# A change to a kernel

A Trainium2 kernel in Tile for eight cores. Each change is traced through the code before it is run; then its result is given, and at the end why.

## The kernel

This version passes the check below.

~~~python
import numpy as np
import concourse.bass as bass
import concourse.tile as tile
from concourse import mybir
AF = mybir.ActivationFunctionType
ALU = mybir.AluOpType
AX = mybir.AxisListType
F32 = mybir.dt.float32
F16 = mybir.dt.float16
BF16 = mybir.dt.bfloat16
I32 = mybir.dt.int32
U32 = mybir.dt.uint32
U16 = mybir.dt.uint16
def input_shard_spec():
    return {"x": (("core_a", "core_b", "hbm"), None, None, None)}
LAYOUT16 = {}
LAYOUT32 = {}
def _consts():
    p = np.arange(128)
    c = p % 32
    b = p // 32
    eye32 = (c[:, None] == c[None, :]).astype(np.float32)
    parts16 = []
    def add16(name, a):
        a = np.asarray(a, np.float32).reshape(128, -1)
        off = sum(q.shape[1] for q in parts16)
        LAYOUT16[name] = (off, a.shape[1])
        parts16.append(a)
    vl = np.zeros((128, 64))
    vh = np.zeros((128, 64))
    for h2 in range(64):
        vl[2 * h2, h2] = vl[2 * h2 + 1, h2] = 0.5
        vh[2 * h2, h2], vh[2 * h2 + 1, h2] = -0.5, 0.5
    add16("VL", vl)
    add16("VH", vh)
    add16("ID", np.eye(128))
    sgn = np.array([[1, -1, -1, 1], [1, -1, 1, -1], [1, 1, -1, -1], [1, 1, 1, 1]], np.float32)
    m1 = np.zeros((128, 128))
    for pb in range(4):
        for pos in range(4):
            for ch in range(32):
                m1[32 * pb + ch, 32 * pos + ch] = 0.5 * sgn[pos, pb]
    add16("M1", m1)
    m3 = np.zeros((128, 4, 128))
    for g in range(4):
        for pos in range(4):
            for ch in range(32):
                m3[32 * g + ch, g, 32 * pos + ch] = 0.5
    add16("M3", m3)
    sel = np.zeros((128, 2, 64))
    for pos in range(4):
        i, j = pos // 2, pos % 2
        for ch in range(32):
            sel[32 * pos + ch, i, 32 * j + ch] = 1
    add16("SEL", sel)
    ca = np.zeros((128, 128))
    ca[p % 32 == 0] = 1
    ca[p % 32 == 1] = 4096
    add16("CA", ca)
    add16("CB", np.full((128, 128), 4096.0))
    add16("CC", np.ones((128, 128)))
    add16("RB", np.full((128, 512), -3072.0))
    add16("RC", np.tile(np.arange(512) / 512.0, (128, 1)))
    k16 = np.concatenate(parts16, 1).astype(np.float16)
    parts32 = []
    def add32(name, a):
        a = np.asarray(a, np.float32).reshape(128, -1)
        off = sum(q.shape[1] for q in parts32)
        LAYOUT32[name] = (off, a.shape[1])
        parts32.append(a)
    add32("A", 0.25 * eye32)
    add32("B", 0.5 * eye32 * (b[:, None] == 0))
    add32("ONES", np.ones((128, 128)))
    add32("NHALF", np.full((128, 128), -0.5))
    add32("eps3", np.full((128, 1), 1e-3))
    add32("pm5", np.full((128, 1), -0.5))
    add32("pp5", np.full((128, 1), 0.5))
    add32("nm2", np.where(b == 0, -2.0, 0.0))
    add32("mhl", np.where(b >= 2, 1.0, 0.0))
    add32("slh", np.where(b < 2, -0.5, 0.5))
    add32("mh", np.where(c == 0, 1.0, 0.0))
    add32("mB", np.where(c == 1, 3072.0, 0.0))
    k32 = np.concatenate(parts32, 1).astype(np.float32)
    return k16, k32
def kernel(tc, ins, outs):
    nc = tc.nc
    PSUM = bass.MemoryType.PSUM
    k16, k32 = _consts()
    d16 = nc.inline_tensor(k16)
    d32 = nc.inline_tensor(k32)
    V, S, G, T = nc.vector, nc.scalar, nc.gpsimd, nc.tensor
    I = {k.replace("L0_conv_", "").replace("L1_conv_", ""): v for k, v in ins.items()}
    mm = T.matmul
    pools = []
    def pool(name, **kw):
        cm = tc.tile_pool(name=name, **kw)
        p = cm.__enter__()
        pools.append(cm)
        return p
    sp = pool("sb", bufs=1)
    dp = pool("db", bufs=2)
    def sb(name, shape, dt):
        return sp.tile(shape, dt, name=name)
    xs = sp.tile([128, 4096], BF16, tag="big0", name="xs")
    xv = I["x"][0].rearrange("h w c -> h (w c)")
    for q in range(4):
        nc.sync.dma_start(xs[:, q * 1024:(q + 1) * 1024], xv[:, q * 1024:(q + 1) * 1024])
    c16 = sb("c16", list(k16.shape), F16)
    nc.scalar.dma_start(c16[:, :384], d16[:, :384])
    c32 = sb("c32", list(k32.shape), F32)
    nc.scalar.dma_start(c32[:], d32[:])
    def K16(n):
        o, l = LAYOUT16[n]
        return c16[:, o:o + l]
    def K32(n):
        o, l = LAYOUT32[n]
        return c32[:, o:o + l]
    w1r = sb("w1r", [128, 38, 32], BF16)
    V.memset(w1r[0:32], 0.0)
    TB = {5: 0, 3: 25, 2: 34}
    for k in (5, 3, 2):
        G.dma_start(w1r[32:128, TB[k]:TB[k] + k * k, :], I["w1%d" % k].rearrange("a b i o -> i (a b) o"))
    vec = sb("vec", [16, 128], BF16)
    names = ["b15", "b13", "b12", "b25", "b23", "b22", "bd1", "bd2", "bd3", "bcb", "bn_gamma", "bn_beta", "bn_mean", "bn_var", "bhf"]
    V.memset(vec[:], 40.0)
    for r, n in enumerate(names):
        eng = (nc.sync, nc.scalar)[r % 2]
        eng.dma_start(vec[r:r + 1, :].rearrange("p (q c) -> p q c", q=4), I[n][:].unsqueeze(0).broadcast_to([4, 32]).unsqueeze(0))
    nc.sync.dma_start(vec[15:16, 32:128], I["bca"][:].unsqueeze(0))
    w2 = sb("w2", [128, 38, 32], BF16)
    wd = sb("wd", [128, 27, 32], BF16)
    wca = sb("wca", [128, 128], BF16)
    V.memset(wca[:, 0:32], 0.0)
    for k in (5, 3, 2):
        for q in range(4):
            (nc.sync, G)[q % 2].dma_start(w2[32 * q:32 * q + 32, TB[k]:TB[k] + k * k, :], I["w2%d" % k].rearrange("a b i o -> i (a b) o"))
    for l in range(3):
        for q in range(4):
            (nc.sync, G)[q % 2].dma_start(wd[32 * q:32 * q + 32, 9 * l:9 * l + 9, :], I["wd%d" % (l + 1)].rearrange("a b i o -> i (a b) o"))
    for q in range(4):
        nc.sync.dma_start(wca[32 * q:32 * q + 32, 32:128], I["wca"][0, 0])
    nc.sync.dma_start(c16[:, 384:], d16[:, 384:])
    wcb = sb("wcb", [128, 9, 32], BF16)
    G.dma_start(wcb[:], I["wcb"].rearrange("a b i o -> i (a b) o"))
    whf = sb("whf", [128, 32], BF16)
    V.memset(whf[0:32], 0.0)
    G.dma_start(whf[32:128], I["whf"][0, 0])
    cbn = sb("cbn", [128, 4, 32], BF16)
    G.dma_start(cbn[:], I["codebook"].rearrange("(k p) c -> p k c", p=128))
    H = sb("H", [128, 68, 68], F16)
    G.memset(H[:], 0.0)
    Y = {k: sb("Y%d" % k, [128, 20, 68], F16) for k in (5, 3, 2)}
    for k in (5, 3, 2):
        G.memset(Y[k][:], 0.0)
    D1 = sb("D1", [128, 8, 4, 68], F16)
    D2 = sb("D2", [128, 20, 68], F16)
    D3 = sb("D3", [128, 8, 4, 68], F16)
    for t in (D1, D2, D3):
        G.memset(t[:], 0.0)
    P = sb("P", [128, 66, 66], F16)
    G.memset(P[:], 0.0)
    lh = sp.tile([128, 64, 2, 32], F16, tag="big1", name="lh")
    xp = xs[:].rearrange("h (w j c) -> h w j c", j=2, c=32)
    for q in range(4):
        sl = slice(16 * q, 16 * q + 16)
        V.tensor_tensor(lh[:, sl, 0, :], xp[:, sl, 0, :], xp[:, sl, 1, :], op=ALU.add)
        V.tensor_tensor(lh[:, sl, 1, :], xp[:, sl, 1, :], xp[:, sl, 0, :], op=ALU.subtract)
    st = sb("st", [128, 8, 6], F32)
    vt = sb("vt", [128, 16], F32)
    with tc.tile_pool(name="ps1", bufs=1, space=PSUM) as pp:
        for q in range(8):
            ps = pp.tile([128, 512], F32, tag="dw", bufs=5, name="dw")
            for w in range(8):
                w2i = 8 * q + w
                for bd in range(4):
                    mm(ps[32 * bd:32 * bd + 32, 64 * w:64 * w + 64], lh[:, w2i, bd // 2, :], K16("VH" if bd % 2 else "VL"),
                       start=(w == 0), stop=(w == 7), skip_group_check=True)
            S.activation(H[:, 2:66, 2 + 8 * q:10 + 8 * q].rearrange("p h w -> p w h"), ps[:].rearrange("p (w h) -> p w h", w=8), AF.Identity)
            V.bn_stats(st[:, q, :], ps[:])
        pv = pp.tile([128, 16], F32, tag="sm", bufs=2, name="pv")
        mm(pv[:], vec[:], K16("ID")[0:16, 0:16], start=True, stop=True)
        V.tensor_copy(vt[:], pv[:])
        mv = sb("mv", [128, 2], F32)
        V.bn_aggr(mv[:], st[:])
        ex = sb("ex", [128, 1], F32)
        V.scalar_tensor_tensor(ex[:], mv[:, 0:1], mv[:, 0:1], mv[:, 1:2], op0=ALU.mult, op1=ALU.add)
        pst = pp.tile([128, 2], F32, tag="sm", bufs=2, name="pst")
        mm(pst[:, 0:1], K32("A"), ex[:], start=True, stop=True, skip_group_check=True)
        mm(pst[:, 1:2], K32("B"), mv[:, 0:1], start=True, stop=True, skip_group_check=True)
        sm = sb("sm", [128, 2], F32)
        V.tensor_copy(sm[:], pst[:])
        vv = sb("vv", [128, 1], F32)
        V.scalar_tensor_tensor(vv[:], sm[:, 1:2], sm[:, 1:2], sm[:, 0:1], op0=ALU.mult, op1=ALU.subtract)
        V.tensor_scalar(vv[:], vv[:], -1.0, 1e-5, op0=ALU.mult, op1=ALU.add)
        rs = sb("rs", [128, 1], F32)
        G.tensor_tensor(rs[:], vv[:], K32("pm5"), op=ALU.pow)
        w1 = sb("w1", [128, 38, 32], F16)
        V.tensor_scalar(w1[:, 0:25], w1r[:, 0:25], rs[:], None, op0=ALU.mult)
        V.tensor_scalar(w1[:, 25:38], w1r[:, 25:38], rs[:], None, op0=ALU.mult)
        cbr = sb("cbr", [128, 4, 4, 32], BF16)
        for q in range(4):
            V.tensor_copy(cbr[:, :, q, :], cbn[:])
        cbe = sb("cbe", [128, 4, 2, 8, 16], BF16)
        for q in range(8):
            G.tensor_copy(cbe[:, :, :, q, :], cbn[:].rearrange("p k (q e) -> p k e q", e=2))
        cbT = sb("cbT", [128, 512], F32)
        cbq = sb("cbq", [128, 512], F32)
        pc = pp.tile([128, 512], F32, tag="sm", bufs=2, name="pc")
        for k in range(4):
            mm(pc[:, 128 * k:128 * k + 128], cbr[:, k].rearrange("p q c -> p (q c)"), K16("ID"), start=(k == 0), stop=(k == 3), skip_group_check=True)
        V.tensor_copy(cbT[:], pc[:])
        V.tensor_tensor(cbq[:], cbT[:], cbT[:], op=ALU.mult)
        tab = sb("tab", [128, 1536, 2], BF16)
        G.memset(tab[:], 0.0)
        for e in range(2):
            pt = pp.tile([128, 512], F32, tag="sm", bufs=2, name="pt")
            for k in range(4):
                mm(pt[:, 128 * k:128 * k + 128], cbe[:, k, e].rearrange("p q c -> p (q c)"), K16("ID"), start=(k == 0), stop=(k == 3), skip_group_check=True)
            V.tensor_copy(tab[:, 512:1024, e], pt[:])
        cmx = sb("cmx", [128, 2], F32)
        pn = pp.tile([128, 512], F32, tag="sm", bufs=2, name="pn")
        mm(pn[:], K32("NHALF")[0:32, :], cbq[0:32, :], start=True, stop=True)
        V.tensor_reduce(cmx[:, 0:1], pn[:], axis=AX.X, op=ALU.min)
        V.tensor_scalar(cmx[:, 0:1], cmx[:, 0:1], -1.0, 1e-30, op0=ALU.mult, op1=ALU.add)
        V.tensor_scalar(cmx[:, 1:2], cmx[:, 0:1], 2.0, None, op0=ALU.mult)
        cm = sb("cm", [128, 1], F32)
        G.tensor_tensor(cm[:], cmx[:, 1:2], K32("pp5"), op=ALU.pow)
    hs = sb("hs", [128, 1], F32)
    V.tensor_scalar(hs[:], sm[:, 1:2], K32("nm2"), rs[:], op0=ALU.mult, op1=ALU.mult)
    hfn = sb("hfn", [128, 64, 64], F16)
    G.tensor_scalar(hfn[:], H[:, 2:66, 2:66], rs[:], hs[:], op0=ALU.mult, op1=ALU.add)
    dg = sb("dg", [128, 1], F32)
    V.tensor_scalar(dg[:], K32("mhl"), rs[:], 1.0, op0=ALU.mult, op1=ALU.add)
    M1s = sb("M1s", [128, 128], F16)
    V.tensor_scalar(M1s[:], K16("M1"), dg[:], None, op0=ALU.mult)
    M2 = sb("M2", [128, 4, 32], F16)
    for q in range(4):
        V.tensor_scalar(M2[:, q, :], whf[:], -0.5 if q < 2 else 0.5, None, op0=ALU.mult)
    bhp = sb("bhp", [128, 1], F32)
    V.tensor_scalar(bhp[:], vt[:, 14:15], K32("slh"), None, op0=ALU.mult)
    bds = sb("bds", [128, 3], F32)
    for l, e in enumerate((3, 5, 7)):
        V.tensor_scalar(bds[:, l:l + 1], vt[:, 6 + l:7 + l], 2.0 ** -e, None, op0=ALU.mult)
    sg = sb("sg", [128, 2], F32)
    vb = sb("vb", [128, 1], F32)
    V.tensor_tensor(vb[:], vt[:, 13:14], K32("eps3"), op=ALU.add)
    G.tensor_tensor(vb[:], vb[:], K32("pm5"), op=ALU.pow)
    V.tensor_tensor(sg[:, 0:1], vb[:], vt[:, 10:11], op=ALU.mult)
    V.tensor_tensor(sg[:, 1:2], vt[:, 9:10], vt[:, 12:13], op=ALU.subtract)
    V.tensor_scalar(sg[:, 1:2], sg[:, 1:2], sg[:, 0:1], vt[:, 11:12], op0=ALU.mult, op1=ALU.add)
    def lrelu(dst, u):
        V.scalar_tensor_tensor(dst, u, 0.3, u, op0=ALU.mult, op1=ALU.max)
    xf = sp.tile([128, 4, 64, 16], F16, tag="big0", name="xf")
    xg = sp.tile([128, 64, 64], F16, tag="big1", name="xg")
    st2 = sb("st2", [128, 8, 6], F32)
    am = sb("am", [128, 8], F32)
    with tc.tile_pool(name="ps2", bufs=1, space=PSUM, reuse_waits="tile") as pp:
        for bi, k in enumerate((5, 3, 2)):
            ps = pp.tile([128, 2, 512], F32, tag="c1", bufs=2, name="c1")
            o = {5: 2, 3: 1, 2: 0}[k]
            for h in range(2):
                for t in range(k * k):
                    dy, dx = t // k - o, t % k - o
                    for g in range(4):
                        r0 = 2 + 16 * g + 8 * h + dy
                        mm(ps[32 * g:32 * g + 32, h, :], w1[:, TB[k] + t, :], H[:, r0:r0 + 8, 2 + dx:66 + dx],
                           start=(t == 0), stop=(t == k * k - 1), skip_group_check=True)
                u = dp.tile([128, 512], F16, tag="u1", name="u1")
                S.activation(u[:], ps[:, h, :], AF.Identity, bias=vt[:, bi:bi + 1])
                lrelu(Y[k][:, 2 + 8 * h:10 + 8 * h, 2:66], u[:].rearrange("p (a b) -> p a b", a=8))
            yk = Y[k]
            for g in range(4):
                if g > 0 and k != 2:
                    G.tensor_copy(yk[32 * g:32 * g + 32, 0:2, 2:66], yk[32 * g - 32:32 * g, 16:18, 2:66])
                if g < 3:
                    G.tensor_copy(yk[32 * g:32 * g + 32, 18:20, 2:66], yk[32 * g + 32:32 * g + 64, 2:4, 2:66])
        acc = sb("acc", [128, 4, 4, 64], F16)
        for bi, k in enumerate((5, 3, 2)):
            pz = pp.tile([128, 4, 512], F32, tag="z", bufs=1, name="z")
            o = {5: 2, 3: 1, 2: 0}[k]
            for t in range(k * k):
                dy, dx = t // k - o, t % k - o
                for c in range(4):
                    for g in range(4):
                        r0 = 2 + 4 * c + dy
                        mm(pz[32 * c:32 * c + 32, g, 0:256], w2[32 * g:32 * g + 32, TB[k] + t, :],
                           Y[k][32 * g:32 * g + 32, r0:r0 + 4, 2 + dx:66 + dx],
                           start=(t == 0), stop=(t == k * k - 1), skip_group_check=True)
            u = dp.tile([128, 4, 4, 64], F16, tag="u2", name="u2")
            S.activation(u[:].rearrange("p a g b -> p g a b"), pz[:, :, 0:256].rearrange("p g (a b) -> p g a b", a=4), AF.Identity, bias=vt[:, 3 + bi:4 + bi])
            if bi == 0:
                lrelu(acc[:], u[:])
            else:
                v = dp.tile([128, 4, 4, 64], F16, tag="v2", name="v2")
                lrelu(v[:], u[:])
                if bi == 1:
                    V.tensor_tensor(acc[:], acc[:], v[:], op=ALU.add)
                else:
                    V.tensor_tensor(D1[:, 2:6, :, 2:66].rearrange("p a g b -> p (a g) b"), acc[:].rearrange("p a g b -> p (a g) b"), v[:].rearrange("p a g b -> p (a g) b"), op=ALU.add)
        def halo_q(D):
            for c in range(4):
                e0, e1 = (V, G)[c % 2], (G, V)[c % 2]
                if c > 0:
                    e0.tensor_copy(D[32 * c:32 * c + 32, 0:2, :, 2:66].rearrange("p a g b -> p (a g) b"), D[32 * c - 32:32 * c, 4:6, :, 2:66].rearrange("p a g b -> p (a g) b"))
                else:
                    e0.tensor_copy(D[0:32, 0:2, 1:4, 2:66], D[96:128, 4:6, 0:3, 2:66])
                if c < 3:
                    e1.tensor_copy(D[32 * c:32 * c + 32, 6:8, :, 2:66].rearrange("p a g b -> p (a g) b"), D[32 * c + 32:32 * c + 64, 2:4, :, 2:66].rearrange("p a g b -> p (a g) b"))
                else:
                    e1.tensor_copy(D[96:128, 6:8, 0:3, 2:66], D[0:32, 2:4, 1:4, 2:66])
        def halo_g(D):
            for g in range(4):
                if g > 0:
                    V.tensor_copy(D[32 * g:32 * g + 32, 0:2, 2:66], D[32 * g - 32:32 * g, 16:18, 2:66])
                if g < 3:
                    G.tensor_copy(D[32 * g:32 * g + 32, 18:20, 2:66], D[32 * g + 32:32 * g + 64, 2:4, 2:66])
        def dil(l, src, quarter):
            pz = pp.tile([128, 4, 512], F32, tag="z", bufs=1, name="z")
            for t in range(9):
                dy, dx = 2 * (t // 3 - 1), 2 * (t % 3 - 1)
                for a in range(4):
                    for b in range(4):
                        if quarter:
                            rhs = src[32 * b:32 * b + 32, 2 + dy:6 + dy, a, 2 + dx:66 + dx]
                        else:
                            rhs = src[32 * b:32 * b + 32, 2 + 4 * a + dy:6 + 4 * a + dy, 2 + dx:66 + dx]
                        mm(pz[32 * a:32 * a + 32, b, 0:256], wd[32 * b:32 * b + 32, 9 * l + t, :], rhs,
                           start=(t == 0), stop=(t == 8), skip_group_check=True)
            sc = (2.0 ** -3, 2.0 ** -2, 2.0 ** -2)[l]
            if quarter:
                u = dp.tile([128, 4, 256], F16, tag="u3", name="u3")
                S.activation(u[:], pz[:, :, 0:256], AF.Identity, bias=bds[:, l:l + 1], scale=sc)
            else:
                u = dp.tile([128, 4, 4, 64], F16, tag="u2", name="u2")
                S.activation(u[:].rearrange("p a g b -> p g a b"), pz[:, :, 0:256].rearrange("p g (a b) -> p g a b", a=4), AF.Identity, bias=bds[:, l:l + 1], scale=sc)
            return u
        halo_q(D1)
        u = dil(0, D1, True)
        lrelu(D2[:, 2:18, 2:66], u[:].rearrange("p g (a b) -> p (g a) b", a=4))
        halo_g(D2)
        u = dil(1, D2, False)
        lrelu(D3[:, 2:6, :, 2:66].rearrange("p a g b -> p (a g) b"), u[:].rearrange("p a g b -> p (a g) b"))
        halo_q(D3)
        u = dil(2, D3, True)
        d3 = sb("d3", [128, 1024], F16)
        lrelu(d3[:], u[:].rearrange("p g n -> p (g n)"))
        S.preload_act_table(AF.Sigmoid)
        for h in range(2):
            pz = pp.tile([128, 4, 512], F32, tag="z", bufs=1, name="z")
            for g in range(4):
                mm(pz[:, g, :], wca[32 * g:32 * g + 32, :], d3[32 * g:32 * g + 32, 512 * h:512 * h + 512], start=True, stop=True)
            al = dp.tile([128, 4, 512], F16, tag="al", name="al")
            for g2 in range(2):
                S.activation(al[:, 2 * g2:2 * g2 + 2], pz[:, 2 * g2:2 * g2 + 2, :], AF.Sigmoid, bias=vt[:, 15:16], scale=2.0 ** 7)
            for g in range(4):
                r0 = 16 * g + 8 * h
                V.tensor_tensor(P[:, 1 + r0:9 + r0, 1:65], al[:, g].rearrange("p (a b) -> p a b", a=8), hfn[:, r0:r0 + 8, :], op=ALU.mult)
        pc = pp.tile([128, 2, 512], F32, tag="c1", bufs=2, name="c1")
        pL = sb("pL", [128, 1024], F16)
        for h in range(2):
            for t in range(9):
                dy, dx = t // 3 - 1, t % 3 - 1
                for g in range(4):
                    r0 = 1 + 16 * g + 8 * h + dy
                    mm(pc[32 * g:32 * g + 32, h, :], wcb[:, t, :], P[:, r0:r0 + 8, 1 + dx:65 + dx],
                       start=(t == 0), stop=(t == 8), skip_group_check=True)
            S.activation(pL[:, 512 * h:512 * h + 512], pc[:, h, :], AF.Silu, bias=sg[:, 1:2], scale=sg[:, 0:1])
        m3 = K16("M3").rearrange("p (g n) -> p g n", g=4)
        for h in range(2):
            for g in range(4):
                r0 = 16 * g + 8 * h
                ps = pp.tile([128, 512], F32, tag="c1", bufs=2, name="x1")
                mm(ps[:], M1s[:], H[:, 2 + r0:10 + r0, 2:66], start=True, stop=False)
                mm(ps[:], M2[:].rearrange("p q c -> p (q c)"), P[:, 1 + r0:9 + r0, 1:65], start=False, stop=False)
                mm(ps[:], m3[:, g, :], pL[:, 512 * h:512 * h + 512], start=False, stop=True)
                S.activation(xf[:, g, :, 8 * h:8 * h + 8].rearrange("p w h -> p h w"), ps[:].rearrange("p (h w) -> p h w", h=8), AF.Identity, bias=bhp[:])
                S.activation(xg[:, :, r0:r0 + 8].rearrange("p w h -> p h w"), ps[:].rearrange("p (h w) -> p h w", h=8), AF.Identity, bias=bhp[:])
                q = 4 * h + g
                V.bn_stats(st2[:, q, :], xf[:, g, :, 8 * h:8 * h + 8])
                V.tensor_reduce(am[:, q:q + 1], xf[:, g, :, 8 * h:8 * h + 8], axis=AX.XY, op=ALU.max, apply_absolute_value=True)
    with tc.tile_pool(name="ps3", bufs=1, space=PSUM, reuse_waits="tile") as pp:
        mv2 = sb("mv2", [128, 3], F32)
        V.bn_aggr(mv2[:, 0:2], st2[:])
        V.scalar_tensor_tensor(mv2[:, 1:2], mv2[:, 0:1], mv2[:, 0:1], mv2[:, 1:2], op0=ALU.mult, op1=ALU.add)
        V.tensor_reduce(mv2[:, 2:3], am[:], axis=AX.X, op=ALU.max)
        pst = pp.tile([128, 2], F32, tag="po", bufs=2, name="pst2")
        mm(pst[:], K32("A"), mv2[:, 0:2], start=True, stop=True)
        s2 = sb("s2", [128, 2], F32)
        V.tensor_copy(s2[:], pst[:])
        v2 = sb("v2s", [128, 1], F32)
        V.scalar_tensor_tensor(v2[:], s2[:, 0:1], s2[:, 0:1], s2[:, 1:2], op0=ALU.mult, op1=ALU.subtract)
        V.tensor_scalar(v2[:], v2[:], -1.0, 1e-5, op0=ALU.mult, op1=ALU.add)
        rs2 = sb("rs2", [128, 1], F32)
        G.tensor_tensor(rs2[:], v2[:], K32("pm5"), op=ALU.pow)
        nm = sb("nm", [128, 1], F32)
        V.tensor_scalar(nm[:], s2[:, 0:1], -1.0, None, op0=ALU.mult)
        ab = sb("ab", [128, 2], F32)
        V.tensor_tensor(ab[:, 0:1], nm[:], s2[:, 0:1], op=ALU.max)
        V.tensor_tensor(ab[:, 0:1], ab[:, 0:1], mv2[:, 2:3], op=ALU.add)
        V.tensor_scalar(ab[:, 0:1], ab[:, 0:1], rs2[:], None, op0=ALU.mult)
        V.tensor_tensor(ab[:, 1:2], ab[:, 0:1], ab[:, 0:1], op=ALU.mult)
        pr = pp.tile([128, 1], F32, tag="po", bufs=2, name="pr")
        mm(pr[:], K32("ONES"), ab[:, 1:2], start=True, stop=True)
        r2 = sb("r2", [128, 1], F32)
        V.tensor_copy(r2[:], pr[:])
        G.tensor_tensor(r2[:], r2[:], K32("pp5"), op=ALU.pow)
        sc = sb("sc", [128, 1], F32)
        V.tensor_scalar(sc[:], r2[:], cm[:], cmx[:, 0:1], op0=ALU.mult, op1=ALU.add)
        V.reciprocal(sc[:], sc[:])
        V.tensor_scalar(sc[:], sc[:], 32000.0, None, op0=ALU.mult)
        nv = sb("nv", [128, 1], F32)
        V.tensor_scalar(nv[:], nm[:], rs2[:], None, op0=ALU.mult)
        L1 = sb("L1", [32, 128], F32)
        V.tensor_scalar(L1[:], K32("ONES")[0:32, :], nv[0:32], None, op0=ALU.mult)
        pb = pp.tile([128, 512], F32, tag="po", bufs=2, name="pb")
        mm(pb[:], K32("NHALF")[0:32, :], cbq[0:32, :], start=True, stop=False)
        mm(pb[:], L1[:], cbT[0:32, :], start=False, stop=True)
        mhs = sb("mhs", [128, 1], F32)
        V.tensor_tensor(mhs[:], K32("mh"), sc[:], op=ALU.mult)
        rA = sb("rA", [128, 512], F16)
        V.tensor_scalar(rA[:], pb[:], mhs[:], K32("mB"), op0=ALU.mult, op1=ALU.add)
        rc = sb("rc", [128, 1], F32)
        V.tensor_tensor(rc[:], rs2[:], sc[:], op=ALU.mult)
        cbs = sb("cbs", [128, 512], F16)
        V.tensor_scalar(cbs[:], cbT[:], rc[:], None, op0=ALU.mult)
        ident = K16("ID")
        sel = K16("SEL").rearrange("p (i n) -> p i n", i=2)
        ixs = [sb("ix%d" % i, [128, 17], U16) for i in range(2)]
        for t in ixs:
            V.memset(t[:], 512)
        evs = [sb("ev%d" % w, [128, 8, 512], BF16) for w in range(8)]
        obs = [sb("ob%d" % w, [128, 512], BF16) for w in range(8)]
        ov = outs[0].rearrange("r (h i) w c -> i h r (w c)", i=2)
        with tc.collective(replica_groups=[list(range(8))], shared_outs=[e[:] for e in evs], sems=8) as cc:
            for W in range(8):
                key = dp.tile([128, 16], F32, tag="key", name="key")
                for s4 in range(4):
                    scs = [pp.tile([128, 2, 512], F32, tag="sc", bufs=3, name="sc") for _ in range(2)]
                    for step in range(4):
                        for pos in range(4):
                            q = 32 * pos
                            out = scs[pos // 2][:, pos % 2, :]
                            if step == 0:
                                mm(out, xf[q:q + 32, s4, 8 * W:8 * W + 8, :].rearrange("p w h -> p (w h)"), cbs[q:q + 32, :], start=True, stop=False)
                            elif step == 1:
                                mm(out, K16("CA")[q:q + 2, :], rA[q:q + 2, :], start=False, stop=False)
                            elif step == 2:
                                mm(out, K16("CB")[q:q + 1, :], K16("RB")[q:q + 1, :], start=False, stop=False)
                            else:
                                mm(out, K16("CC")[q:q + 1, :], K16("RC")[q:q + 1, :], start=False, stop=True)
                    for i in range(2):
                        V.tensor_reduce(key[:].rearrange("p (j i s) -> p i s j", j=2, i=2)[:, i, s4, :], scs[i][:], axis=AX.X, op=ALU.max)
                ki = dp.tile([128, 16], I32, tag="ki", name="ki")
                V.tensor_scalar(ki[:], key[:], 512.0, None, op0=ALU.mult)
                ix = ixs[W % 2]
                V.tensor_scalar(ix[:, 0:16], ki[:].bitcast(U16).rearrange("p (n e) -> p n e", e=2)[:, :, 0], 511, 512, op0=ALU.bitwise_and, op1=ALU.bitwise_or)
                gt = dp.tile([128, 257], U32, tag="gt", name="gt")
                G.indirect_copy(gt[:], tab[:].rearrange("p n e -> p (n e)").bitcast(U32), ix[:], i_know_this_is_slow=True)
                po = pp.tile([128, 512], F32, tag="po", bufs=2, name="po")
                for g in range(8):
                    for i in range(2):
                        mm(po[64 * i:64 * i + 64, 64 * g:64 * g + 64], xg[:, 8 * W + g, :], sel[:, i, :],
                           start=(g == 0), stop=False, skip_group_check=True)
                gb = gt[:].bitcast(BF16)[:, 0:512].rearrange("p (j n e) -> p j n e", j=2, e=2)
                pov = po[:].rearrange("p (g j q e) -> p j e g q", g=8, j=2, e=2)
                for j in range(2):
                    for e in range(2):
                        mm(pov[:, j, e], gb[:, j, :, e], ident, start=False, stop=(j == 1 and e == 1), skip_group_check=True)
                S.activation(obs[W][:], po[:], AF.Identity)
                cc.remote_dma_broadcast_einops(evs[W][:], obs[W][:], remote_sem=cc.sems[W], repeat="R p f -> S p R f")
            for W in range(8):
                cc.wait_inc(cc.sems[W], 16, acquire=[evs[W][:]])
                for i in range(2):
                    (nc.sync, nc.scalar)[i].dma_start(ov[i][:, :, 512 * W:512 * W + 512], evs[W][64 * i:64 * i + 64])
    for cm_ in reversed(pools):
        cm_.__exit__(None, None, None)
~~~

## The check

Each version is built for the chip and then run in the instruction-level simulator with its race detector on. The run must end, and the outputs must be finite and agree with the reference within bounds. A version can fail by a data race, a semaphore race, a deadlock, NaN or inf, wrong values, a read of memory that it has not written, or a refusal by the build. The simulator fills memory that was never written with NaN and refuses most reads of bytes that still belong to an earlier tile. Tile gives a tile its slot at its first write; tiles of one tag take their slots in the order in which the code first writes them, while other ready work may be reordered; a deadlock over slots is found when the kernel is built.

## Change 1, to the kernel above

~~~diff
--- before.py
+++ after.py
@@ -60,7 +60,7 @@
     add16("CB", np.full((128, 128), 4096.0))
     add16("CC", np.ones((128, 128)))
     add16("RB", np.full((128, 512), -3072.0))
-    add16("RC", np.tile(np.arange(512) / 512.0, (128, 1)))
+    add16("RC", np.tile(np.where(np.arange(512) < 256, np.arange(512) / 512.0, 0.5), (128, 1)))
     k16 = np.concatenate(parts16, 1).astype(np.float16)
     parts32 = []
     def add32(name, a):
@@ -103,62 +103,73 @@
         return sp.tile(shape, dt, name=name)
     xs = sp.tile([128, 4096], BF16, tag="big0", name="xs")
     xv = I["x"][0].rearrange("h w c -> h (w c)")
-    for q in range(4):
-        nc.sync.dma_start(xs[:, q * 1024:(q + 1) * 1024], xv[:, q * 1024:(q + 1) * 1024])
     c16 = sb("c16", list(k16.shape), F16)
-    nc.scalar.dma_start(c16[:, :384], d16[:, :384])
     c32 = sb("c32", list(k32.shape), F32)
-    nc.scalar.dma_start(c32[:], d32[:])
     def K16(n):
         o, l = LAYOUT16[n]
         return c16[:, o:o + l]
     def K32(n):
         o, l = LAYOUT32[n]
         return c32[:, o:o + l]
+    TB = {5: 0, 3: 25, 2: 34}
     w1r = sb("w1r", [128, 38, 32], BF16)
-    V.memset(w1r[0:32], 0.0)
-    TB = {5: 0, 3: 25, 2: 34}
-    for k in (5, 3, 2):
-        G.dma_start(w1r[32:128, TB[k]:TB[k] + k * k, :], I["w1%d" % k].rearrange("a b i o -> i (a b) o"))
     vec = sb("vec", [16, 128], BF16)
-    names = ["b15", "b13", "b12", "b25", "b23", "b22", "bd1", "bd2", "bd3", "bcb", "bn_gamma", "bn_beta", "bn_mean", "bn_var", "bhf"]
-    V.memset(vec[:], 40.0)
-    for r, n in enumerate(names):
-        eng = (nc.sync, nc.scalar)[r % 2]
-        eng.dma_start(vec[r:r + 1, :].rearrange("p (q c) -> p q c", q=4), I[n][:].unsqueeze(0).broadcast_to([4, 32]).unsqueeze(0))
-    nc.sync.dma_start(vec[15:16, 32:128], I["bca"][:].unsqueeze(0))
     w2 = sb("w2", [128, 38, 32], BF16)
     wd = sb("wd", [128, 27, 32], BF16)
     wca = sb("wca", [128, 128], BF16)
+    wcb = sb("wcb", [128, 9, 32], BF16)
+    whf = sb("whf", [128, 32], BF16)
+    cbn = sb("cbn", [128, 4, 32], BF16)
+    V.memset(vec[:], 40.0)
+    V.memset(w1r[0:32], 0.0)
     V.memset(wca[:, 0:32], 0.0)
+    V.memset(whf[0:32], 0.0)
+    nc.sync.dma_start(xs[:, 0:1024], xv[:, 0:1024])
+    nc.scalar.dma_start(c16[:, :128], d16[:, :128])
+    nc.scalar.dma_start(xs[:, 1024:2048], xv[:, 1024:2048])
+    nc.sync.dma_start(xs[:, 2048:3072], xv[:, 2048:3072])
+    nc.scalar.dma_start(xs[:, 3072:4096], xv[:, 3072:4096])
+    nc.scalar.dma_start(c32[:], d32[:])
+    for k in (5, 3, 2):
+        nc.sync.dma_start(w1r[32:128, TB[k]:TB[k] + k * k, :], I["w1%d" % k].rearrange("a b i o -> i (a b) o"))
+    names = ["b15", "b13", "b12", "b25", "b23", "b22", "bd1", "bd2", "bd3", "bcb", "bn_gamma", "bn_beta", "bn_mean", "bn_var", "bhf"]
+    for r, n in enumerate(names):
+        nc.sync.dma_start(vec[r:r + 1, :].rearrange("p (q c) -> p q c", q=4), I[n][:].unsqueeze(0).broadcast_to([4, 32]).unsqueeze(0))
+    nc.sync.dma_start(vec[15:16, 32:128], I["bca"][:].unsqueeze(0))
+    nc.sync.dma_start(c16[:, 128:], d16[:, 128:])
+    nc.sync.dma_start(cbn[:], I["codebook"].rearrange("(k p) c -> p k c", p=128))
     for k in (5, 3, 2):
         for q in range(4):
-            (nc.sync, G)[q % 2].dma_start(w2[32 * q:32 * q + 32, TB[k]:TB[k] + k * k, :], I["w2%d" % k].rearrange("a b i o -> i (a b) o"))
+            nc.sync.dma_start(w2[32 * q:32 * q + 32, TB[k]:TB[k] + k * k, :], I["w2%d" % k].rearrange("a b i o -> i (a b) o"))
     for l in range(3):
         for q in range(4):
-            (nc.sync, G)[q % 2].dma_start(wd[32 * q:32 * q + 32, 9 * l:9 * l + 9, :], I["wd%d" % (l + 1)].rearrange("a b i o -> i (a b) o"))
+            nc.sync.dma_start(wd[32 * q:32 * q + 32, 9 * l:9 * l + 9, :], I["wd%d" % (l + 1)].rearrange("a b i o -> i (a b) o"))
     for q in range(4):
         nc.sync.dma_start(wca[32 * q:32 * q + 32, 32:128], I["wca"][0, 0])
-    nc.sync.dma_start(c16[:, 384:], d16[:, 384:])
-    wcb = sb("wcb", [128, 9, 32], BF16)
-    G.dma_start(wcb[:], I["wcb"].rearrange("a b i o -> i (a b) o"))
-    whf = sb("whf", [128, 32], BF16)
-    V.memset(whf[0:32], 0.0)
-    G.dma_start(whf[32:128], I["whf"][0, 0])
-    cbn = sb("cbn", [128, 4, 32], BF16)
-    G.dma_start(cbn[:], I["codebook"].rearrange("(k p) c -> p k c", p=128))
+    nc.sync.dma_start(wcb[:], I["wcb"].rearrange("a b i o -> i (a b) o"))
+    nc.sync.dma_start(whf[32:128], I["whf"][0, 0])
+    def border(eng, t, p):
+        R, C = t.shape[-2], t.shape[-1]
+        eng.memset(t[:, 0:p, :], 0.0)
+        eng.memset(t[:, R - p:R, :], 0.0)
+        eng.memset(t[:, p:R - p, 0:p], 0.0)
+        eng.memset(t[:, p:R - p, C - p:C], 0.0)
     H = sb("H", [128, 68, 68], F16)
-    G.memset(H[:], 0.0)
+    border(G, H, 2)
     Y = {k: sb("Y%d" % k, [128, 20, 68], F16) for k in (5, 3, 2)}
     for k in (5, 3, 2):
-        G.memset(Y[k][:], 0.0)
+        border(G, Y[k], 2)
     D1 = sb("D1", [128, 8, 4, 68], F16)
     D2 = sb("D2", [128, 20, 68], F16)
     D3 = sb("D3", [128, 8, 4, 68], F16)
-    for t in (D1, D2, D3):
-        G.memset(t[:], 0.0)
+    border(G, D2, 2)
+    for t in (D1, D3):
+        G.memset(t[:, 0:2], 0.0)
+        G.memset(t[:, 6:8], 0.0)
+        G.memset(t[:, :, :, 0:2], 0.0)
+        G.memset(t[:, :, :, 66:68], 0.0)
     P = sb("P", [128, 66, 66], F16)
-    G.memset(P[:], 0.0)
+    border(G, P, 1)
     lh = sp.tile([128, 64, 2, 32], F16, tag="big1", name="lh")
     xp = xs[:].rearrange("h (w j c) -> h w j c", j=2, c=32)
     for q in range(4):
@@ -210,8 +221,8 @@
             mm(pc[:, 128 * k:128 * k + 128], cbr[:, k].rearrange("p q c -> p (q c)"), K16("ID"), start=(k == 0), stop=(k == 3), skip_group_check=True)
         V.tensor_copy(cbT[:], pc[:])
         V.tensor_tensor(cbq[:], cbT[:], cbT[:], op=ALU.mult)
+        V.tensor_tensor(cbT[:, 256:], cbT[:, 256:], cbT[:, :256], op=ALU.subtract)
         tab = sb("tab", [128, 1536, 2], BF16)
-        G.memset(tab[:], 0.0)
         for e in range(2):
             pt = pp.tile([128, 512], F32, tag="sm", bufs=2, name="pt")
             for k in range(4):
@@ -225,6 +236,7 @@
         V.tensor_scalar(cmx[:, 1:2], cmx[:, 0:1], 2.0, None, op0=ALU.mult)
         cm = sb("cm", [128, 1], F32)
         G.tensor_tensor(cm[:], cmx[:, 1:2], K32("pp5"), op=ALU.pow)
+        V.tensor_tensor(cbq[:, 256:], cbq[:, 256:], cbq[:, :256], op=ALU.subtract)
     hs = sb("hs", [128, 1], F32)
     V.tensor_scalar(hs[:], sm[:, 1:2], K32("nm2"), rs[:], op0=ALU.mult, op1=ALU.mult)
     hfn = sb("hfn", [128, 64, 64], F16)
@@ -431,46 +443,65 @@
         evs = [sb("ev%d" % w, [128, 8, 512], BF16) for w in range(8)]
         obs = [sb("ob%d" % w, [128, 512], BF16) for w in range(8)]
         ov = outs[0].rearrange("r (h i) w c -> i h r (w c)", i=2)
+        junk = sb("junk", [128, 256], BF16)
+        gts = {}
+        def scores(W, s4, key):
+            scs = [pp.tile([128, 2, 512], F32, tag="sc", bufs=3, name="sc") for _ in range(2)]
+            for step in range(4):
+                for pos in range(4):
+                    q = 32 * pos
+                    out = scs[pos // 2][:, pos % 2, :]
+                    if step == 0:
+                        mm(out, xf[q:q + 32, s4, 8 * W:8 * W + 8, :].rearrange("p w h -> p (w h)"), cbs[q:q + 32, :], start=True, stop=False)
+                    elif step == 1:
+                        mm(out, K16("CA")[q:q + 2, :], rA[q:q + 2, :], start=False, stop=False)
+                    elif step == 2:
+                        mm(out, K16("CB")[q:q + 1, :], K16("RB")[q:q + 1, :], start=False, stop=False)
+                    else:
+                        mm(out, K16("CC")[q:q + 1, :], K16("RC")[q:q + 1, :], start=False, stop=True)
+            for i in range(2):
+                rl = dp.tile([128, 2, 256], F32, tag="rl", bufs=3, name="rl")
+                S.activation(rl[:], scs[i][:, :, 256:512], AF.Relu)
+                for j in range(2):
+                    kc = 8 * j + 4 * i + s4
+                    V.tensor_tensor_reduce(junk[:], scs[i][:, j, 0:256], rl[:, j], 1.0, -1e9, ALU.add, ALU.max, key[:, kc:kc + 1])
+        def gather(W, key):
+            ki = dp.tile([128, 16], I32, tag="ki", name="ki")
+            V.tensor_scalar(ki[:], key[:], 512.0, None, op0=ALU.mult)
+            ix = ixs[W % 2]
+            V.tensor_scalar(ix[:, 0:16], ki[:].bitcast(U16).rearrange("p (n e) -> p n e", e=2)[:, :, 0], 511, 512, op0=ALU.bitwise_and, op1=ALU.bitwise_or)
+            gt = dp.tile([128, 257], U32, tag="gt", name="gt")
+            G.indirect_copy(gt[:], tab[:].rearrange("p n e -> p (n e)").bitcast(U32), ix[:], i_know_this_is_slow=True)
+            gts[W] = gt
+        def emit(W, cc):
+            po = pp.tile([128, 512], F32, tag="po", bufs=2, name="po")
+            for g in range(8):
+                for i in range(2):
+                    mm(po[64 * i:64 * i + 64, 64 * g:64 * g + 64], xg[:, 8 * W + g, :], sel[:, i, :],
+                       start=(g == 0), stop=False, skip_group_check=True)
+            gb = gts[W][:].bitcast(BF16)[:, 0:512].rearrange("p (j n e) -> p j n e", j=2, e=2)
+            pov = po[:].rearrange("p (g j q e) -> p j e g q", g=8, j=2, e=2)
+            for j in range(2):
+                for e in range(2):
+                    mm(pov[:, j, e], gb[:, j, :, e], ident, start=False, stop=(j == 1 and e == 1), skip_group_check=True)
+            S.activation(obs[W][:], po[:], AF.Identity)
+            cc.remote_dma_broadcast_einops(evs[W][:], obs[W][:], remote_sem=cc.sems[W], repeat="R p f -> S p R f")
+        def store(W, cc):
+            cc.wait_inc(cc.sems[W], 16, acquire=[evs[W][:]])
+            for i in range(2):
+                nc.sync.dma_start(ov[i][:, :, 512 * W:512 * W + 512], evs[W][64 * i:64 * i + 64])
         with tc.collective(replica_groups=[list(range(8))], shared_outs=[e[:] for e in evs], sems=8) as cc:
             for W in range(8):
                 key = dp.tile([128, 16], F32, tag="key", name="key")
                 for s4 in range(4):
-                    scs = [pp.tile([128, 2, 512], F32, tag="sc", bufs=3, name="sc") for _ in range(2)]
-                    for step in range(4):
-                        for pos in range(4):
-                            q = 32 * pos
-                            out = scs[pos // 2][:, pos % 2, :]
-                            if step == 0:
-                                mm(out, xf[q:q + 32, s4, 8 * W:8 * W + 8, :].rearrange("p w h -> p (w h)"), cbs[q:q + 32, :], start=True, stop=False)
-                            elif step == 1:
-                                mm(out, K16("CA")[q:q + 2, :], rA[q:q + 2, :], start=False, stop=False)
-                            elif step == 2:
-                                mm(out, K16("CB")[q:q + 1, :], K16("RB")[q:q + 1, :], start=False, stop=False)
-                            else:
-                                mm(out, K16("CC")[q:q + 1, :], K16("RC")[q:q + 1, :], start=False, stop=True)
-                    for i in range(2):
-                        V.tensor_reduce(key[:].rearrange("p (j i s) -> p i s j", j=2, i=2)[:, i, s4, :], scs[i][:], axis=AX.X, op=ALU.max)
-                ki = dp.tile([128, 16], I32, tag="ki", name="ki")
-                V.tensor_scalar(ki[:], key[:], 512.0, None, op0=ALU.mult)
-                ix = ixs[W % 2]
-                V.tensor_scalar(ix[:, 0:16], ki[:].bitcast(U16).rearrange("p (n e) -> p n e", e=2)[:, :, 0], 511, 512, op0=ALU.bitwise_and, op1=ALU.bitwise_or)
-                gt = dp.tile([128, 257], U32, tag="gt", name="gt")
-                G.indirect_copy(gt[:], tab[:].rearrange("p n e -> p (n e)").bitcast(U32), ix[:], i_know_this_is_slow=True)
-                po = pp.tile([128, 512], F32, tag="po", bufs=2, name="po")
-                for g in range(8):
-                    for i in range(2):
-                        mm(po[64 * i:64 * i + 64, 64 * g:64 * g + 64], xg[:, 8 * W + g, :], sel[:, i, :],
-                           start=(g == 0), stop=False, skip_group_check=True)
-                gb = gt[:].bitcast(BF16)[:, 0:512].rearrange("p (j n e) -> p j n e", j=2, e=2)
-                pov = po[:].rearrange("p (g j q e) -> p j e g q", g=8, j=2, e=2)
-                for j in range(2):
-                    for e in range(2):
-                        mm(pov[:, j, e], gb[:, j, :, e], ident, start=False, stop=(j == 1 and e == 1), skip_group_check=True)
-                S.activation(obs[W][:], po[:], AF.Identity)
-                cc.remote_dma_broadcast_einops(evs[W][:], obs[W][:], remote_sem=cc.sems[W], repeat="R p f -> S p R f")
-            for W in range(8):
-                cc.wait_inc(cc.sems[W], 16, acquire=[evs[W][:]])
-                for i in range(2):
-                    (nc.sync, nc.scalar)[i].dma_start(ov[i][:, :, 512 * W:512 * W + 512], evs[W][64 * i:64 * i + 64])
+                    scores(W, s4, key)
+                    if s4 == 2 and W > 0:
+                        emit(W - 1, cc)
+                gather(W, key)
+                if W > 1:
+                    store(W - 2, cc)
+            emit(7, cc)
+            store(6, cc)
+            store(7, cc)
     for cm_ in reversed(pools):
         cm_.__exit__(None, None, None)
~~~

### Trace

1. The hunks, in order.
 - `RC` becomes idx/512 for columns 0..255 and 0.5 for 256..511.
 - Load section: tiles are declared first and memsets come early. The loads of `xs` are split over sync and scalar, and `c16` is cut at column 128 instead of 384. `w1r`, half of `w2` and `wd`, `wcb`, `whf` and `cbn` move from `G` to sync.
 - Full memsets of `H`, `Y`, `D1`, `D2`, `D3` and `P` become border memsets.
 - `cbT[:, 256:]` and `cbq[:, 256:]` become differences in place. The memset of `tab` goes.
 - Final loop: `tensor_reduce` becomes a Relu to `rl` (new tag, 3 slots) plus `tensor_tensor_reduce` with `junk`. `emit` is delayed by one trip, `store(W - 2)` moves into trip W of the loop, and all stores issue from sync.

2. Loads. Sync-queue DMAs cannot cast (the Trainium skill, DMA page: cast is SWDGE only). Does a moved load cast? Already on sync or scalar are `xs`, `vec`, `wca` and the even q of `w2` and `wd`, all into BF16 tiles, so those inputs are 16-bit. `w1*`, `wcb`, `whf` and `codebook` were on `G` only, and their dtype is not printed. The companion weights are BF16, so a different dtype is unlikely, but no line closes this.

3. The `c16` cut. Column offsets are VL 0, VH 64, ID 128. `[:, :128]` holds VL and VH, and `[:, 128:]` holds ID onward. Together they cover 0..2431. `w1r[0:32]`, `whf[0:32]` and `wca[:, 0:32]` are still zeroed. `vec` is set to 40.0 before its row loads, an overlap in one tile that Tile orders.

4. Borders of `H`: rows 0:2 and 66:68, then rows 2:66 at columns 0:2 and 66:68. The interior is written by `H[:, 2:66, 2 + 8 * q:10 + 8 * q]`: q=0 gives 2:10, q=3 gives 26:34, q=7 gives 58:66. Complete.
 `Y` has R=20: rows 0:2 and 18:20, and the sides of 2:18. `lrelu` fills 2:10 and 10:18 at 2:66. For k=2 the top halo is not copied and stays zero, as before.
 `P` has p=1: rows 0 and 65, columns 0 and 65. The products fill rows 1+r0..9+r0 for r0 in 0,8,..,56 at columns 1:65. Complete.

5. `D1` and `D3`: `t[:, 0:2]`, `t[:, 6:8]`, and columns 0:2 and 66:68 over all rows. The interior `[2:6, :, 2:66]` comes from the add or `lrelu`. Is a halo corner left unwritten? For c=0, `D[0:32, 0:2, 1:4, 2:66]` is copied and g=0 keeps the zero. For c=3, `6:8, 0:3` is copied and g=3 keeps the zero. `D2` takes border 2 and its 2:18 is filled by `lrelu`. The overlapping memsets are on one engine and in one tile, an overlap that Tile orders. Closed.

6. The difference algebra. `cbq` is squared from `cbT` before the `cbT` subtraction. The matmul into `pn` reads the full `cbq`, and the `cbq` subtraction is written after it, so Tile keeps that write behind the read. `cmx` therefore still bounds real norms.
 `pb` then holds norm + nv·c for columns 0..255 and the difference B−A for 256..511, since both `cbq` and `cbT` are differenced. `cbs` is scaled from the same `cbT`. Each in-place subtraction writes columns 256.. and reads 256.. and :256, with no shifted overlap.

7. Rounding trick. Step 1 adds 4096·3072 = 12582912 and step 2 subtracts it. Differences reach about 64000, far below 4194304, so the sum stays in [2^23, 2^24) and rounds to an integer. Column A gives n + idx/512. Column D gives m + 0.5.
 - m=3: relu 3.5, and the sum is n+3+(idx+256)/512, the index of B.
 - m=0: relu 0.5, choosing B on a tie, as the old maximum did.
 - m=-1: -0.5, relu 0, choosing A.
 Bits: |key| ≤ about 32000 with 9 fraction bits needs 24 bits. The relu needs only one fraction bit. Does `rA` overflow F16? The bound on a difference is 64000 < 65504. Two roundings instead of one shift scores by about 1 in 32000, which moves only near ties.

8. `tensor_tensor_reduce(junk, scs[i][:, j, 0:256], rl[:, j], 1.0, -1e9, add, max, key[:, kc])`. One input is PSUM and one SBUF, which is legal (the Trainium skill, PSUM page: at most one PSUM tensor input). Does the BF16 `junk` spoil the key? The accumulator is kept apart from the stream output and its destination `key` is F32. The skill's page on write accounting and state says flop and accumulator are separate resources, so the cast of `junk` should not reach it. The Trainium skill does not state this instruction's argument order.
 Column: kc = 8j+4i+s4. The old view `(j i s)` gives the same. All 16 columns are written: j,i in 0,1 and s4 in 0..3.

9. PSUM banks. `sc` is 2 banks × 3 and `po` is 1 × 2, 8 in all. Can ScalarE and VectorE meet in one bank? The Relu reads `scs[i][:, :, 256:512]`, and V reads the same banks only after `rl`, its input, is written. The other i uses other banks. The next PE write to the slot waits for its release, which depends on both readers. `rl` has 3 slots with 2 used per call, each released by V.

10. `tab` without memset. Written: `tab[:, 512:1024, e]` for e=0,1, each by a copy of `pt`. Indices: `(ki & 511) | 512` gives 512..1023, and `ix[:, 16]` stays 512. No gathered word lies outside. The operand spans all 1536 entries, though, and 0:512 and 1024:1536 are never written. It is bitcast to U32, so a float NaN test on the operand has nothing to see, and values come only through the indices. Whether the simulator refuses the untouched span is not shown. This is the main residue.

11. Order in the loop.
 - W=0: scores, gather(0).
 - W=1: after s4=2, emit(0), then gather(1).
 - W=2: emit(1), gather(2), store(0).
 - W=7: emit(6), gather(7), store(5). Then emit(7), store(6), store(7).
 `gt` has 2 slots. gt(2) is first written after gt(0) was read by emit(0), so no slot cycle. `key` and `ki` are consumed in gather(W). `ixs[W % 2]` is rewritten two gathers later.

12. Semaphores. `sems[W]` is distinct for each W, and each is waited once for 16, as before. store(W−2) follows emit(W−1) in the text, so every core has written its send W−2 before waiting on it, and no cross-core cycle is written. `acquire=[evs[W][:]]` covers both sync stores.

13. Space in bytes per partition.
 - Big tags 16384, c16 4864, c32 2080, weights with vec and cbn 8000, H 9248, Y 8160, D1..D3 11424, P 8712: 68872.
 - w1, cbr, cbe, cbT, cbq 9600; tab 6144; hfn 8192; acc, d3, pL 6144; L1, rA, cbs, M1s, M2 3072: 102024.
 - evs 65536, obs 8192: 175752.
 - u1, u2, v2, u3, al 22528; gt, key, ki 2368: 200648.
 - Small tiles about 1376: 202024. New rl 6144 and junk 512: 208680.
 The limit is about 208 KiB (224 − 16 KiB), so about 4100 bytes remain. It fits.

14. Weighing. No certain fault was found. The riskiest new access is the gather over a partly unwritten `tab`, closed for values by `op1=ALU.bitwise_or` with 512. After it come the unseen input dtypes on sync, and the accumulator form. The forecast is a pass. If it fails, the unwritten span of `tab` is the likeliest place.

Verdict before the run: it passes the check (chance of passing: 76 in 100).

### Result

The version read memory that it had not written, or went out of bounds.

~~~text
concourse.bass_interp.WorkerFailure: Worker process crashed during simulation: 1 (exit code 1), 2 (exit code 1), 3 (exit code 1), 4 (exit code 1), 5 (exit code 1), 6 (exit code 1), 7 (exit code 1), 8 (exit code 1)
Worker 1 raised RuntimeError: Attempt to read data for sbuf tensor tab_552 (id: 38) accessed memory that's partially uninitialized
(The other workers' errors are in this exception's `raised`, and on stderr.)
~~~

## Trying a fix

Step 10 named this fault as its main residue. The `tab_552` of the message is `tab`: `G.indirect_copy` takes all 1536 entries, while the copies of `pt` write only 512:1024. Without the memset, 0:512 and 1024:1536 are unwritten. Both spans need a write.

~~~diff
--- before.py
+++ after.py
@@ -224,4 +224,6 @@
         V.tensor_tensor(cbT[:, 256:], cbT[:, 256:], cbT[:, :256], op=ALU.subtract)
         tab = sb("tab", [128, 1536, 2], BF16)
+        G.memset(tab[:, 0:512], 0.0)
+        G.memset(tab[:, 1024:1536], 0.0)
         for e in range(2):
             pt = pp.tile([128, 512], F32, tag="sm", bufs=2, name="pt")
~~~

The two memsets and the copies of `pt` cover entries 0:512, 512:1024 and 1024:1536, so the whole gather operand is written. They are disjoint from the copies and add no space. The first gather follows the scores of W=0, so `tensor_tensor_reduce` has already been built and probably run. What remains is a fault hidden behind the gather: wrong keys from the new maximum, or the delayed sends and the moved stores. Chance of passing: 84 in 100.

The patched version passed the check.

The run confirms that the fills of 0:512 and 1024:1536 satisfy the check, and that no later fault showed; the patched version was not run on a chip. The patch only quiets the check: no index picks either span. It gives up part of the removed memset. "Both spans need a write" is too strong: a table of the 512 real entries, with the OR by 512 dropped and `ix` preset to 0, would likely do too, untested.

## Why change 1 failed

The simulator judges the data operand of the indirect copy as a whole, not the entries that the indices pick. That rule comes from the message together with this code. By the index arithmetic a chip would likely gather the same words without the fills (not run). Before the change `G.memset(tab[:], 0.0)` had written the whole table.

The trace in hindsight. Step 10 found the place, and step 14 then treated it as closed "for values" by the OR with 512. That answers which words are selected, not which bytes the operand declares. The check lists a read of memory not written as its own failure, apart from NaN, so the remark that a U32 bitcast leaves a NaN test nothing to see was beside the point. A known mismatch between operand and writers deserved more weight than a pass at 76 in 100.

Step 12 described each core as waiting on a semaphore in sequence. `cc.wait_inc` executes nothing here; the later stores reading `evs[W]` wait for the count of 16. The conclusion of no cycle survives. Step 8 leaned on a page about accumulator and output flops to clear the BF16 `junk`; that rests on inference about how the output cast relates to `key`. The patched version keeps this form and passed, so the check accepted it.

To carry over. When a memset of a lookup table is removed, compare the whole table operand of the indirect copy with the remaining writes. In this simulator an index mask that avoids the unwritten entries does not excuse them.
